# Transformer network with token-shifted windowed attention and gated feed-forward layers

A Trainium2 kernel in raw Bass, and a series of changes to it. Each change is traced through the code, then its result is given.

The network keeps its main activations, `X`, in SBUF and runs in stages, each of which opens one block with a queue per engine. In `ffn_stage` every compute engine walks the same list from `groups`: a prologue, then a `run` for each of the eight time steps of a layer and one more for the last MLP, in which projections, transposes, score quads and the MLP of the step before are interleaved. The two PSUM banks of `proj_ps` are shared by the q, k and v projections and by the `qt` and `kt` transposes, numbered by `proj_use`, and `wait_proj_bank` makes the tensor engine wait for the reader of the use two numbers back. Ordering between engines rests on `Count` semaphores, whose `at(g, k)` adds a starting credit to the expected increments.

## The inputs

The reference program's inputs, by name, type and shape:

~~~text
L0_attn_a_x: float32 [4, 1024, 128]
L0_attn_a_conv_w: float32 [128, 1, 4]
L0_attn_a_conv_b: float32 [128]
L0_attn_a_qk_w: float32 [256, 128]
L0_attn_a_v_w: float32 [256, 128]
L0_attn_a_g_w: float32 [256, 128]
L0_attn_a_g_b: float32 [256]
L0_attn_a_o_w: float32 [128, 256]
L0_attn_a_ln_g: float32 [128]
L0_attn_a_ln_b: float32 [128]
L0_attn_a_freqs: float32 [16, 16]
L0_attn_a_gamma: float32 [16, 1, 1]
L0_attn_b_Wq: float32 [128, 128]
L0_attn_b_Wk: float32 [128, 128]
L0_attn_b_Wv: float32 [128, 128]
L0_attn_b_Wo: float32 [128, 128]
L0_ffn_wqkv: float32 [2, 128, 1536]
L0_ffn_q_scale: float32 [2, 64]
L0_ffn_k_scale: float32 [2, 64]
L0_ffn_wo: float32 [2, 512, 128]
L0_ffn_ln_g: float32 [2, 128]
L0_ffn_ln_b: float32 [2, 128]
L0_ffn_w1: float32 [2, 128, 682]
L0_ffn_b1: float32 [2, 682]
L0_ffn_w2: float32 [2, 341, 128]
L0_ffn_b2: float32 [2, 128]
~~~

## The kernel

This version passes the check below. Parts that the changes do not touch are left out, as marked.

~~~python
import math
from contextlib import ExitStack
import concourse.bass as bass
from concourse import mybir
P = 128
NB, T = 4, 1024
NT = T // P
PAD = 4
EPS = 1e-5
F32 = mybir.dt.float32
BF16 = mybir.dt.bfloat16
ALU = mybir.AluOpType
ACT = mybir.ActivationFunctionType
AX_X = mybir.AxisListType.X
DEPTH = 2
NH, DH = 8, 64
INNER = NH * DH
NPAIR = NH // 2
WIN = 64
WK = P + WIN
HID_DIM = P * 4 * 2 // 3
NHC = 3
HC = -(-HID_DIM // NHC)
QUAD = 4
NQ = NH // QUAD
NSTEP = NB * NQ
LAG = 3
PR = 4
CT = 2
TABLES = CT + 1 + 10 * CT + 2
BH, BD = 16, 8
BG = 4
NG = NB * BH // BG
PARTS = 3
KS9 = PARTS * PARTS * BD
def hidden(j):
    return min(HC, HID_DIM - j * HC)
class Count:
    def __init__(self, sem, per, credit=0):
        self.sem, self.per, self.credit = sem, per, credit
    def at(self, g, k):
        return g * self.per + (self.credit + k)
def allocators(nc, ctx, prefix):
    def sb(name, shape, dt=F32):
        return ctx.enter_context(nc.sbuf_tensor(prefix + name, shape, dt))
    def ps(name, shape, dt=F32):
        return ctx.enter_context(nc.psum_tensor(prefix + name, shape, dt))
    def sem(name):
        return nc.alloc_semaphore(prefix + name)
    return sb, ps, sem
class Norm:
    N = 512
    def __init__(self, sb, sem, keep, chunks, banks, sq=None):
        self.keep, self.chunks, self.banks = keep, chunks, banks
        self.sq = sb("n_sq", [P, 2, self.N]) if sq is None else sq
        self.hc = sb("n_hc", [P, 2, self.N])
        self.rs = sb("n_rs", [P, 2, self.N])
# ... lines 58 to 111 left out
def ffn_stage(nc, d, keep, stage):
    X, ident = keep["X"], keep["ident"]
    with nc.cleanup_on_exit(), ExitStack() as ctx:
        sb, ps, sem = allocators(nc, ctx, f"ffn{stage}_")
        Y = sb("Y", [P, 2, NB, PAD + T])
        U = sb("U", [P, NB, PAD + T])
# ... lines 118 to 123 left out
        LG = sb("LG", [P, 1])
        LB = sb("LB", [P, 1])
        QS = sb("QS", [P, 2, DH])
# ... lines 127 to 130 left out
        RAW = sb("RAW", [P, 2, 2, NH, DH])
        SQ = sb("SQ", [P, 2, NH, DH])
        SS = sb("SS", [P, 2 * NH])
        SC = sb("SC", [P, 2, 2 * NH])
        RN = sb("RN", [P, 2, 2 * NH])
# ... lines 136 to 138 left out
        QK = sb("QK", [P, 2, NPAIR, P])
        QT = sb("QT", [P, 2, NPAIR, 2, P])
        KT = sb("KT", [P, NB, NPAIR, WK])
        Vcur = sb("Vcur", [P, NB, INNER])
        Voff = sb("Voff", [P, NB, INNER])
        NM = sb("NM", [P, PR, QUAD])
        DEN = sb("DEN", [P, PR, QUAD])
        RDEN = sb("RDEN", [P, PR, QUAD])
        PB = sb("PB", [P, PR, QUAD, P])
        PT = sb("PT", [P, 2, QUAD, P])
        OT = sb("OT", [P, NPAIR, NB, P])
        H2 = sb("H2", [P, NB, P])
        HN = sb("HN", [P, NB * P])
        AG = sb("AG", [HC, 2, NHC, NB * P])
        proj_ps = [ps(f"proj{i}", [P, 512]) for i in range(2)]
        score_ps = [ps(f"score{i}", [P, 512]) for i in range(2)]
        turn_ps = [ps(f"turn{i}", [P, 512]) for i in range(2)]
        mlp_ps = [ps(f"mlp{i}", [P, 512]) for i in range(2)]
        norm = Norm(sb, sem, keep, NB * T // Norm.N, [proj_ps[0], proj_ps[1], score_ps[0], score_ps[1]],
                    sq=T1[:, 0, :, :, :].rearrange("p c h k -> p c (h k)"))
        SQ2, HC2, RS = norm.rs[:, 1, :], norm.hc[:, 0, :], norm.rs[:, 0, :]
        s_const, s_w, s_zero, s_scaled, s_added = (sem(n) for n in ("const", "w", "zero", "scaled", "added"))
        s_half = sem("half")
        count = lambda name, per, credit=0: Count(sem(name), per, credit)
        h1_low, h1_high = count("h1_low", 1), count("h1_high", 1)
        qk_proj, v_proj = count("qk_proj", 2 * NB), count("v_proj", NB, 1)
        raw = count("raw", 2 * NB)
        sumsq, clamped, rnorm = count("sumsq", NB, 1), count("clamped", NB, 1), count("rnorm", NB, 2)
        roped, rope_sum, qk = count("roped", NB, 2), count("rope_sum", NB), count("qk", NB, 2)
        qk_turned = count("qk_turned", 2 * NB, 1)
        qt, kshift, kt = count("qt", NB, 2), count("kshift", NB), count("kt", NB, NB)
        vshift, v_ready = count("vshift", NB), count("v_ready", NB, NB)
        scores, negmax, probs = count("scores", NSTEP, NSTEP), count("negmax", NSTEP), count("probs", NSTEP, 2)
        rden, normed = count("rden", NSTEP), count("normed", NSTEP)
        p_turned, pt = count("p_turned", NSTEP, PR), count("pt", NSTEP)
        o, ot = count("o", NSTEP, NSTEP), count("ot", NSTEP, 2)
        MLP_MM = 3 + 2 * NHC + 1
        mlp_mm = count("mlp_mm", MLP_MM, MLP_MM)
        u, h2 = count("u", 1), count("h2", 1)
        centred, squared = count("centred", 1), count("squared", 1)
        lnvar, rstd, hn = count("lnvar", 1), count("rstd", 1), count("hn", 2)
        gate, value = count("gate", NHC, 1), count("value", NHC)
        gelu, hid, ynext = count("gelu", 1), count("hid", 1), count("ynext", 1, NT)
        PROJ_USE = [("q", 2), ("k", 2), ("v", 2), ("qt", 1), ("kt", 1)]
        def proj_use(kind, b):
            place = next(i for i, use in enumerate(PROJ_USE) if use[0] == kind)
            return len(PROJ_USE) * (b - PROJ_USE[place][1]) + place
        def proj_bank(kind, b):
            return proj_ps[proj_use(kind, b) % 2]
        def wait_proj_bank(pe, kind, b, g):
            step, place = divmod(proj_use(kind, b) - 2, len(PROJ_USE))
            was, ahead = PROJ_USE[place]
            c = step + ahead
            if was in "qk":
                pe.wait_ge(raw.sem, raw.at(g, 2 * c + 1 + "qk".index(was)))
            elif was == "v":
                pe.wait_ge(v_ready.sem, v_ready.at(g, c + 1))
            elif was == "qt":
                pe.wait_ge(qt.sem, qt.at(g, c + 1))
            else:
                pe.wait_ge(kt.sem, kt.at(g, c + 1))
        MLP_AT = {(1, 0): 0, (1, 1): 1, (2, 0): 2, (2, 1): 3, (3, 0): 4, (3, 1): 5}
        def groups(eng, enter, attention, quad, mlp):
            def run(g, t, l, now, before, ahead):
                for b in range(NB):
                    for r in range(NQ):
                        if now or NQ * b + r < LAG:
                            quad(NQ * b + r, g, t, now, before)
                        for name, to in (("proj", b + 2), ("turn", b + 1)) if r == 0 else ():
                            if to < NB and now:
                                alone = name == "turn" and b + 2 >= NB and not ahead
                                attention("turn_alone" if alone else name, to, g, t, l)
                            if to >= NB and ahead:
                                attention(name, to - NB, g + 1, t + 1, l)
                        if before and (b, r) in MLP_AT:
                            mlp(MLP_AT[b, r], g - 1, t - 1, l)
                    if b == 1 and ahead:
                        attention("h1", 0, g + 1, t + 1, l)
            with eng.Fori(0, DEPTH) as l:
                enter(l)
                g = l * NT
                attention("h1", 0, g, 0, l)
                attention("proj", 0, g, 0, l)
                attention("first", 0, g, 0, l)
                attention("proj", 1, g, 0, l)
                attention("turn", 0, g, 0, l)
                run(g, 0, l, True, False, True)
                with eng.Fori(1, NT - 1) as t:
                    run(l * NT + t, t, l, True, True, True)
                run(l * NT + NT - 1, NT - 1, l, True, True, False)
                run(l * NT + NT, NT, l, False, True, False)
        def cols(t, late=0):
            return bass.ds(t * P + (PAD - late), P)
        NLOAD = 2 + 5 * NHC + 5 + 2
        block = ctx.enter_context(nc.Block())
        @block.sync
        def _(sp):
            sp.dma_start(masks[:, :, :], d["band"]).then_inc(s_const, 16)
            sp.wait_ge(s_zero, 2)
            with sp.Fori(0, DEPTH) as l:
                sp.wait_ge(ynext.sem, l * NT + NT)
                def load(dst, src):
                    sp.dma_start(dst, src).then_inc(s_w, 16)
                load(Wqkv[:, :, :], d["wqkv"][bass.ds(l, 1), :, :].rearrange("a k (c n) -> k (a c) n", c=3))
                load(Wo[:, :, :], d["wo"][bass.ds(l, 1), :, :].rearrange("a (q k) n -> k (a q) n", k=P))
                for j in range(NHC):
                    n = hidden(j)
                    for h in range(2):
                        at = h * HID_DIM + j * HC
                        load(W1[:, h, j, 0:n], d["w1"][bass.ds(l, 1), :, at:at + n].rearrange("a k n -> k (a n)"))
                        load(B1[0:n, h, j:j + 1], d["b1"][bass.ds(l, 1), at:at + n].rearrange("a n -> n a"))
# ... lines 250 to 256 left out
                sp.wait_ge(s_scaled, 3 * l + 1)
                load(rope0[:, :, :, :], d["rope"][1])
        @block.tensor
        def _(pe):
            norm.tensor(pe, lambda c: X[:, c * 512:(c + 1) * 512])
            pe.wait_ge(s_const, 16)
            pe.sem_inc(scores.sem, scores.credit)
            pe.sem_inc(v_proj.sem, v_proj.credit)
            pe.sem_inc(qk_turned.sem, qk_turned.credit)
            pe.sem_inc(p_turned.sem, p_turned.credit)
            pe.sem_inc(o.sem, o.credit)
            pe.sem_inc(mlp_mm.sem, mlp_mm.credit)
            def enter(l):
                pe.wait_ge(s_w, l * (16 * NLOAD) + 16 * NLOAD)
            def attention(name, n, g, t, l):
                if name == "proj":
                    b = n
                    if b == 0:
                        pe.wait_ge(h1_low.sem, h1_low.at(g, 1))
                        pe.wait_ge(h1_high.sem, h1_high.at(g, 1))
                    for c, kind in enumerate("qkv"):
                        wait_proj_bank(pe, kind, b, g)
                        done = v_proj if kind == "v" else qk_proj
                        pe.matmul(proj_bank(kind, b)[:, :], H1[:, b, :], Wqkv[:, c, :], start=True, stop=True)\
                          .then_inc(done.sem, 1)
                if name == "first":
                    pe.wait_ge(raw.sem, raw.at(g, 2))
                    pe.wait_ge(v_ready.sem, v_ready.at(g, 1))
                if name in ("turn", "turn_alone"):
                    b = n
                    pe.wait_ge(qk.sem, qk.at(g, b + 1))
                    for c, kind in enumerate(("qt", "kt")):
                        if name == "turn":
                            wait_proj_bank(pe, kind, b, g)
                        else:
                            was = (kt, qt)[c]
                            pe.wait_ge(was.sem, was.at(g, b))
                        bank = proj_bank(kind, b)
                        for p in range(NPAIR):
                            last = pe.transpose(bank[:, p * P:(p + 1) * P], QK[:, c, p, :], ident[:, :])
                        last.then_inc(qk_turned.sem, 1)
            def quad(n, g, t, now, before):
                if now:
                    s, b, r = n, n // NQ, n % NQ
                    if r == 0:
                        pe.wait_ge(qt.sem, qt.at(g, b + 1))
                        pe.wait_ge(kt.sem, kt.at(g, b + 1))
                    pe.wait_ge(probs.sem, probs.at(g, s - 1))
                    bank = score_ps[s % 2]
                    mask = masks[:, bass.ds(t, 1), :].broadcast_to([P, QUAD, P])
                    pe.matmul(bank[:, :], keep["identb"][:, :], mask, start=True, stop=True)
                    for i in range(QUAD):
                        p, e = (r * QUAD + i) // 2, i % 2
                        for w in range(2):
                            rows = slice(w * WIN, (w + 1) * WIN)
                            last = pe.matmul(bank[rows, i * P:(i + 1) * P], QT[:, b % 2, p, e, rows],
                                             KT[:, b, p, w * WIN:w * WIN + P], start=False,
                                             stop=True, skip_group_check=True)
                    last.then_inc(scores.sem, 1)
                s = n - (LAG - 1)
                if now if s >= 0 else before:
                    pe.wait_ge(normed.sem, normed.at(g, s + 1))
                    pe.wait_ge(ot.sem, ot.at(g, s - 1))
                    for i in range(QUAD):
                        last = pe.transpose(turn_ps[s % 2][:, i * P:(i + 1) * P], PB[:, s % PR, i, :], ident[:, :])
                    last.then_inc(p_turned.sem, 1)
                s = n - LAG
                if now if s >= 0 else before:
                    b, r = s % NSTEP // NQ, s % NQ
                    pe.wait_ge(pt.sem, pt.at(g, s + 1))
                    if r == 0:
                        pe.wait_ge(v_ready.sem, v_ready.at(g, s // NQ + 1))
                    for i in range(QUAD):
                        head, e = r * QUAD + i, i % 2
                        for w, V in enumerate((Voff, Vcur)):
                            at = (i // 2) * P + w * WIN
                            last = pe.matmul(turn_ps[s % 2][e * DH:(e + 1) * DH, at:at + WIN],
                                             V[:, b, head * DH:(head + 1) * DH],
                                             PT[:, s % 2, i, w * WIN:(w + 1) * WIN], start=True, stop=True)
                    last.then_inc(o.sem, 1)
            def mlp(n, g, t, l):
                bank = mlp_ps
                if n == 0:
                    pe.wait_ge(ot.sem, ot.at(g, NSTEP))
                    pe.wait_ge(gate.sem, gate.at(g - 1, NHC))
                    for p in range(NPAIR):
                        last = pe.matmul(bank[0][:, :], Wo[:, p, :], OT[:, p, :, :], start=(p == 0),
                                         stop=(p == NPAIR - 1))
                    last.then_inc(mlp_mm.sem, 1)
                if n == 1:
                    pe.wait_ge(h2.sem, h2.at(g, 1))
                    pe.wait_ge(ynext.sem, ynext.at(g - 1, 1))
                    pe.matmul(bank[1][:, :], keep["centre"][:, :], H2[:, :, :], start=True, stop=True)\
                      .then_inc(mlp_mm.sem, 1)
                if n == 2:
                    pe.wait_ge(squared.sem, squared.at(g, 1))
                    pe.wait_ge(u.sem, u.at(g, 1))
                    pe.matmul(bank[0][:, :], keep["mean"][:, :], SQ2, start=True, stop=True)\
                      .then_inc(mlp_mm.sem, 1)
                if n in (3, 4):
                    for j in ((0,) if n == 3 else range(1, NHC)):
                        if j == 0:
                            pe.wait_ge(hn.sem, hn.at(g, 2))
                            pe.wait_ge(centred.sem, centred.at(g, 1))
                            pe.wait_ge(lnvar.sem, lnvar.at(g, 1))
                        else:
                            pe.wait_ge(value.sem, value.at(g, j))
                        pe.matmul(bank[1][0:HC, :], W1[:, 0, j, :], HN[:, :], start=True, stop=True)\
                          .then_inc(mlp_mm.sem, 1)
                        if j:
                            pe.wait_ge(gate.sem, gate.at(g, j))
                        pe.matmul(bank[0][0:HC, :], W1[:, 1, j, :], HN[:, :], start=True, stop=True)\
                          .then_inc(mlp_mm.sem, 1)
                if n == 5:
                    pe.wait_ge(hid.sem, hid.at(g, 1))
                    pe.wait_ge(value.sem, value.at(g, NHC))
                    for j in range(NHC):
                        last = pe.matmul(bank[1][:, :], W2[:, j, :], AG[:, 0, j, :], start=(j == 0),
                                         stop=(j == NHC - 1))
                    last.then_inc(mlp_mm.sem, 1)
            groups(pe, enter, attention, quad, mlp)
        @block.scalar
        def _(act):
            norm.scalar(act)
            act.sem_inc(qt.sem, qt.credit)
            act.sem_inc(v_ready.sem, v_ready.credit)
            act.sem_inc(probs.sem, probs.credit)
            act.sem_inc(ot.sem, ot.credit)
            act.wait_ge(norm.s_out, norm.chunks)
            act.wait_ge(s_zero, 5)
            def enter(l):
                act.wait_ge(s_w, l * (16 * NLOAD) + 16 * NLOAD)
            def attention(name, n, g, t, l):
                if name == "h1":
                    act.wait_ge(ynext.sem, ynext.at(g - NT, 1))
                    act.wait_ge(v_proj.sem, v_proj.at(g, 0))
                    act.activation(H1[64:P, :, :], Y[64:P, bass.ds(l, 1), :, cols(t, 1)]
                                   .rearrange("p a b c -> p (a b) c"), ACT.Copy).then_inc(h1_high.sem, 1)
                if name == "proj":
                    b = n
                    act.wait_ge(sumsq.sem, sumsq.at(g, b))
                    act.wait_ge(roped.sem, roped.at(g, b - 1))
                    for c in range(2):
                        act.wait_ge(qk_proj.sem, qk_proj.at(g, 2 * b + c + 1))
                        bank = proj_bank("qk"[c], b)[:, :].rearrange("p (h e) -> p h e", e=DH)
                        act.activation(SQ[:, c, :, :], bank, ACT.Square)
                        act.activation(RAW[:, b % 2, c, :, :], bank, ACT.Copy).then_inc(raw.sem, 1)
                    act.wait_ge(v_proj.sem, v_proj.at(g, b + 1))
                    act.wait_ge(vshift.sem, vshift.at(g, b + 1))
                    bank = proj_bank("v", b)
                    act.activation(Vcur[:, b, :], bank[:, :], ACT.Copy)
                    act.activation(Voff[WIN:P, b, :], bank[0:WIN, :], ACT.Copy).then_inc(v_ready.sem, 1)
                if name in ("turn", "turn_alone"):
                    b = n
                    act.wait_ge(qk_turned.sem, qk_turned.at(g, 2 * b + 1))
                    act.wait_ge(scores.sem, scores.at(g, NQ * (b - 1)))
                    bank = proj_bank("qt", b)[:, :].rearrange("p (q c) -> p q c", q=NPAIR)
                    act.activation(QT[0:DH, b % 2, :, 0, :], bank[0:DH], ACT.Copy)
                    act.activation(QT[DH:P, b % 2, :, 1, :], bank[DH:P], ACT.Copy).then_inc(qt.sem, 1)
            def quad(n, g, t, now, before):
                if now:
                    s = n
                    act.wait_ge(negmax.sem, negmax.at(g, s + 1))
                    act.wait_ge(p_turned.sem, p_turned.at(g, s - PR + 1))
                    for i in range(QUAD):
                        last = act.activation(PB[:, s % PR, i, :], score_ps[s % 2][:, i * P:(i + 1) * P],
                                              ACT.Exp, bias=NM[:, s % PR, i:i + 1],
                                              accum_out=DEN[:, s % PR, i:i + 1])
                    last.then_inc(probs.sem, 1)
                s = n - LAG
                if now if s >= 0 else before:
                    act.wait_ge(o.sem, o.at(g, s + 1))
                    if s == 0:
                        act.wait_ge(mlp_mm.sem, mlp_mm.at(g - 1, 1))
                    b, p = s % NSTEP // NQ, (s % NQ) * QUAD // 2
                    act.activation(OT[:, p:p + QUAD // 2, b, :],
                                   turn_ps[s % 2][:, 0:QUAD // 2 * P].rearrange("p (q c) -> p q c", c=P),
                                   ACT.Copy).then_inc(ot.sem, 1)
            def mlp(n, g, t, l):
                if n == 0:
                    act.wait_ge(u.sem, u.at(g, 1))
                    act.activation(H2[0:64, :, :], U[0:64, :, cols(t)], ACT.Copy)
                    act.activation(H2[64:P, :, :], U[64:P, :, cols(t, 1)], ACT.Copy).then_inc(h2.sem, 1)
                if n == 1:
                    act.wait_ge(centred.sem, centred.at(g, 1))
                    act.activation(SQ2, HC2, ACT.Square).then_inc(squared.sem, 1)
                if n == 2:
                    act.wait_ge(mlp_mm.sem, mlp_mm.at(g, 3))
                    act.activation(RS, mlp_ps[0][:, :], ACT.Ln, bias=keep["eps"][:, :]).then_inc(lnvar.sem, 1)
                    act.wait_ge(lnvar.sem, lnvar.at(g, 1))
                    act.activation(RS, RS, ACT.Exp, scale=-0.5).then_inc(rstd.sem, 1)
                if n in (3, 4):
                    for j in ((0,) if n == 3 else range(1, NHC)):
                        act.wait_ge(mlp_mm.sem, mlp_mm.at(g, 4 + 2 * j))
                        act.activation(AG[:, 0, j, :], mlp_ps[1][0:HC, :], ACT.Identity,
                                       bias=B1[:, 0, j:j + 1]).then_inc(value.sem, 1)
                if n == 4:
                    act.wait_ge(gate.sem, gate.at(g, NHC))
                    act.activation(AG[:, 1, :, :], AG[:, 1, :, :], ACT.Gelu).then_inc(gelu.sem, 1)
            groups(act, enter, attention, quad, mlp)
        @block.vector
        def _(dve):
# ... lines 459 to 467 left out
            def fill(c, hc, rs):
                b, half = c // 2, c % 2
                return dve.tensor_tensor(Y[:, 0, b, PAD + half * 512:PAD + (half + 1) * 512], hc, rs, ALU.mult)
            norm.vector(dve, fill)
            dve.wait_ge(s_zero, 6)
            dve.wait_ge(norm.s_out, norm.chunks)
            for c in (sumsq, clamped, roped, qk, kt, gate, ynext):
                dve.sem_inc(c.sem, c.credit)
            def enter(l):
                dve.wait_ge(s_w, l * (16 * NLOAD) + 16 * (NLOAD - 1))
                spread = lambda a: a.unsqueeze(1).broadcast_to([P, NT] + list(a.shape[1:]))
                dve.tensor_tensor(rope[:, 0, :, :, :], rope0[:, :, :, :], spread(QS[:, :, :]), ALU.mult)\
                   .then_inc(s_scaled, 1)
                dve.wait_ge(s_w, l * (16 * NLOAD) + 16 * NLOAD)
                for h in range(2):
                    a, b = slice(32 * h, 32 * h + 32), slice(32 - 32 * h, 64 - 32 * h)
                    dve.tensor_tensor(rope[:, 1, :, :, a], rope0[:, :, :, a], spread(QS[:, :, b]), ALU.mult)\
                       .then_inc(s_scaled, 1)
                dve.wait_ge(s_scaled, 3 * l + 3)
            def attention(name, n, g, t, l):
                if name == "h1":
                    dve.wait_ge(ynext.sem, ynext.at(g - NT, 1))
                    dve.wait_ge(v_proj.sem, v_proj.at(g, 0))
                    dve.tensor_copy(H1[0:64, :, :], Y[0:64, bass.ds(l, 1), :, cols(t)]
                                    .rearrange("p a b c -> p (a b) c")).then_inc(h1_low.sem, 1)
                if name == "proj":
                    b = n
                    dve.wait_ge(v_ready.sem, v_ready.at(g - 1, b + 1))
                    dve.wait_ge(o.sem, o.at(g - 1, NQ * (b + 1)))
                    dve.tensor_copy(Voff[0:WIN, b, :], Vcur[WIN:P, b, :]).then_inc(vshift.sem, 1)
                    dve.wait_ge(kt.sem, kt.at(g - 1, b + 1))
                    dve.wait_ge(scores.sem, scores.at(g - 1, NQ * (b + 1)))
                    dve.tensor_copy(KT[:, b, :, 0:WIN], KT[:, b, :, P:WK]).then_inc(kshift.sem, 1)
                    dve.wait_ge(raw.sem, raw.at(g, 2 * b + 2))
                    dve.wait_ge(clamped.sem, clamped.at(g, b))
                    dve.reduce_sum(SS[:, :], SQ[:, :, :, :].rearrange("p c h e -> p (c h) e"), AX_X)\
                       .then_inc(sumsq.sem, 1)
                    tab = lambda k: rope[:, k, bass.ds(t, 1), :, :].rearrange("p a c e -> p (a c) e")
                    spread = lambda a: a.unsqueeze(2).broadcast_to([P, 2, NH, a.shape[-1]])
                    dve.wait_ge(qk.sem, qk.at(g, b - 1))
                    dve.tensor_tensor(T1[:, b % 2, :, :, :], RAW[:, b % 2, :, :, :], spread(tab(0)), ALU.mult)
                    dve.wait_ge(sumsq.sem, sumsq.at(g, b + 1))
                    dve.wait_ge(rnorm.sem, rnorm.at(g, b - 1))
                    dve.tensor_scalar(SC[:, b % 2, :], SS[:, :], 1e-24, None, ALU.max).then_inc(clamped.sem, 1)
                    for h in range(2):
                        a, c = slice(32 * h, 32 * h + 32), slice(32 - 32 * h, 64 - 32 * h)
                        last = dve.tensor_tensor(T2[:, b % 2, :, :, a], RAW[:, b % 2, :, :, c],
                                                 spread(tab(1)[:, :, a]), ALU.mult)
                    last.then_inc(roped.sem, 1)
                if name in ("turn", "turn_alone"):
                    b = n
                    dve.wait_ge(rope_sum.sem, rope_sum.at(g, b + 1))
                    dve.wait_ge(rnorm.sem, rnorm.at(g, b + 1))
                    dve.wait_ge(qk_turned.sem, qk_turned.at(g, 2 * b))
                    dve.tensor_tensor(QK[:, :, :, :].rearrange("p c q (e k) -> p (c q e) k", k=DH),
                                      T1[:, b % 2, :, :, :].rearrange("p c h k -> p (c h) k"),
                                      RN[:, b % 2, :].unsqueeze(2).broadcast_to([P, 2 * NH, DH]), ALU.mult)\
                       .then_inc(qk.sem, 1)
                    dve.wait_ge(qk_turned.sem, qk_turned.at(g, 2 * b + 2))
                    dve.wait_ge(kshift.sem, kshift.at(g, b + 1))
                    dve.tensor_copy(KT[:, b, :, WIN:WK], proj_bank("kt", b)[:, :].rearrange("p (q c) -> p q c", q=NPAIR))\
                       .then_inc(kt.sem, 1)
            def quad(n, g, t, now, before):
                if now:
                    s = n
                    dve.wait_ge(scores.sem, scores.at(g, s + 1))
                    dve.tensor_reduce(NM[:, s % PR, :], score_ps[s % 2][:, :].rearrange("p (i k) -> p i k", i=QUAD),
                                      AX_X, ALU.max, negate=True).then_inc(negmax.sem, 1)
                s = n - 1
                if now if s >= 0 else before:
                    dve.wait_ge(probs.sem, probs.at(g, s + 1))
                    dve.reciprocal(RDEN[:, s % PR, :], DEN[:, s % PR, :]).then_inc(rden.sem, 1)
                s = n - (LAG - 1)
                if now if s >= 0 else before:
                    dve.wait_ge(p_turned.sem, p_turned.at(g, s + 1))
                    dve.tensor_copy(PT[:, s % 2, :, :].rearrange("p i k -> p (i k)"), turn_ps[s % 2][:, :])\
                       .then_inc(pt.sem, 1)
            def mlp(n, g, t, l):
                if n == 0:
                    dve.wait_ge(mlp_mm.sem, mlp_mm.at(g, 1))
                    dve.tensor_tensor(U[:, :, cols(t)], mlp_ps[0][:, :].rearrange("p (b c) -> p b c", b=NB),
                                      Y[:, bass.ds(l, 1), :, cols(t)].rearrange("p a b c -> p (a b) c"), ALU.add)\
                       .then_inc(u.sem, 1)
                if n == 1:
                    dve.wait_ge(mlp_mm.sem, mlp_mm.at(g, 2))
                    dve.tensor_copy(HC2, mlp_ps[1][:, :]).then_inc(centred.sem, 1)
                if n == 2:
                    dve.wait_ge(centred.sem, centred.at(g, 1))
                    dve.wait_ge(rstd.sem, rstd.at(g, 1))
                    dve.tensor_tensor(HN[:, :], HC2, RS, ALU.mult).then_inc(hn.sem, 1)
                    dve.wait_ge(hn.sem, hn.at(g, 1))
                    dve.tensor_scalar(HN[:, :], HN[:, :], LG[:, :], LB[:, :], ALU.mult, ALU.add)\
                       .then_inc(hn.sem, 1)
                if n in (3, 4):
                    for j in ((0,) if n == 3 else range(1, NHC)):
                        dve.wait_ge(mlp_mm.sem, mlp_mm.at(g, 5 + 2 * j))
                        dve.tensor_scalar(AG[:, 1, j, :], mlp_ps[0][0:HC, :], B1[:, 1, j:j + 1], None, ALU.add)\
                           .then_inc(gate.sem, 1)
                if n == 4:
                    dve.wait_ge(gelu.sem, gelu.at(g, 1))
                    dve.wait_ge(value.sem, value.at(g, NHC))
                    dve.tensor_tensor(AG[:, 0, :, :], AG[:, 0, :, :], AG[:, 1, :, :], ALU.mult).then_inc(hid.sem, 1)
                if n == 5:
                    other = l * -1 + 1
                    dve.wait_ge(mlp_mm.sem, mlp_mm.at(g, MLP_MM))
                    dve.scalar_tensor_tensor(
                        out=Y[:, bass.ds(other, 1), :, cols(t)].rearrange("p a b c -> p (a b) c"),
                        in0=mlp_ps[1][:, :].rearrange("p (b c) -> p b c", b=NB), scalar=B2[:, 0:1],
                        in1=U[:, :, cols(t)], op0=ALU.add, op1=ALU.add).then_inc(ynext.sem, 1)
            groups(dve, enter, attention, quad, mlp)
            dve.wait_ge(ynext.sem, ynext.at(DEPTH * NT - 1, 1))
            for b in range(NB):
# ... lines 580 to 583 left out
        def _(pool):
            pool.memset(mhalf[:, :], -0.5).then_inc(s_half, 1)
            pool.wait_ge(s_half, 1)
            pool.sem_inc(rnorm.sem, rnorm.credit)
            def attention(name, n, g, t, l):
                if name == "proj":
                    b = n
                    pool.wait_ge(clamped.sem, clamped.at(g, b + 1))
                    pool.tensor_tensor(RN[:, b % 2, :], SC[:, b % 2, :], mhalf[:, :], ALU.pow).then_inc(rnorm.sem, 1)
                    pool.wait_ge(roped.sem, roped.at(g, b + 1))
                    pool.tensor_tensor(T1[:, b % 2, :, :, :], T1[:, b % 2, :, :, :], T2[:, b % 2, :, :, :], ALU.add)\
                        .then_inc(rope_sum.sem, 1)
            def quad(n, g, t, now, before):
                s = n - 1
                if now if s >= 0 else before:
                    pool.wait_ge(rden.sem, rden.at(g, s + 1))
                    pool.tensor_tensor(PB[:, s % PR, :, :], PB[:, s % PR, :, :],
                                       RDEN[:, s % PR, :].unsqueeze(2).broadcast_to([P, QUAD, P]), ALU.mult)\
                        .then_inc(normed.sem, 1)
            groups(pool, lambda l: None, attention, quad, lambda *a: None)
def attn_a_stage(nc, d, keep):
    X, ident = keep["X"], keep["ident"]
    with nc.cleanup_on_exit(), ExitStack() as ctx:
        sb, ps, sem = allocators(nc, ctx, "attn_a_")
        XIN = sb("XIN", [P, NB * NT, P])
        XN = sb("XN", [P, NB, PAD + T])
# ... lines 610 to 624 left out
        XC = sb("XC", [P, T])
        SQ = sb("SQ", [P, T])
        RAW = sb("RAW", [P, T])
        RN = sb("RN", [P, T])
        Q = sb("Q", [P, PAD + T])
        A = sb("A", [P, T])
        G = sb("G", [P, T])
        M = sb("M", [P, T])
        OUT = sb("OUT", [P, CT, T])
# ... lines 634 to 648 left out
        NWA = 14
        block = ctx.enter_context(nc.Block())
        @block.sync
        def _(sp):
            for b in range(NB):
                sp.dma_start(XIN[:, b * NT:(b + 1) * NT, :], d["x"][b].rearrange("(t p) c -> p t c", p=P)).then_inc(s_x, 16)
            for n in ("ident", "centre", "mean", "eps", "identb"):
                sp.dma_start(keep[n][:, :], d[n]).then_inc(s_x, 16)
# ... lines 657 to 696 left out
            def product(banks, weights, source):
                for h in range(2):
                    last = pe.matmul(banks[h][:, :], weights, source[:, h * 512:(h + 1) * 512], start=True, stop=True)
                return last
# ... lines 701 to 728 left out
        def both(banks):
            return banks
# ... lines 731 to 742 left out
            def halves(dst, banks, func, **more):
                for h in range(2):
                    last = act.activation(dst[:, h * 512:(h + 1) * 512], banks[h][:, :], func, **more)
                return last
# ... lines 747 to 776 left out
        def _(dve):
# ... lines 778 to 780 left out
            def fill(c, hc, rs):
                b, half = c // 2, c % 2
                return dve.tensor_tensor(XN[:, b, PAD + half * 512:PAD + (half + 1) * 512], hc, rs, ALU.mult)
# ... lines 784 to 788 left out
            BIG = 1.5 * 2.0 ** 23
# ... lines 790 to 889 left out
def wait(eng, sem, value):
    if not isinstance(value, int) or value > 0:
        eng.wait_ge(sem, value)
def attn_b_stage(nc, d, keep):
    X = keep["X"]
    with nc.cleanup_on_exit(), ExitStack() as ctx:
        sb, ps, sem = allocators(nc, ctx, "attn_b_")
        XN = sb("XN", [P, NB, T])
        XB = sb("XB", [P, T])
        W = sb("W", [P, 4, P])
# ... lines 900 to 903 left out
        R = sb("R", [P, T])
        RP = sb("RP", [P, 2, PARTS, T], BF16)
        VB = sb("VB", [P, NG, NT, BG, BD + 1])
        VQ = sb("VQ", [P, BG, NT, BD + 1])
        QS = sb("QS", [KS9 + PARTS, BG, T], BF16)
        KS = sb("KS", [KS9 + PARTS, BG, T], BF16)
        ones = sb("ones", [PARTS, BG, T], BF16)
        NX = sb("NX", [P, 2, 2, NT])
        NM = sb("NM", [P, 2, NT])
        NP = sb("NP", [P, 2, PARTS, NT], BF16)
        NR = sb("NR", [P, 2, NT])
        zeros = sb("zeros", [P, NT])
        MT = sb("MT", [PARTS * NT, 2, P], BF16)
        PT = sb("PT", [P, 4, T])
        OS = sb("OS", [BD + 1, 2, T])
        OA = sb("OA", [P, 2, T])
        DA = sb("DA", [P, 2, T])
# ... lines 921 to 923 left out
        qk_dram = nc.dram_tensor("attn_b_qk_parts", (2, PARTS, NB * P, T), BF16, kind="Internal").ap()
        o_dram = nc.dram_tensor("attn_b_o", (NB * BH, BD + 1, T), F32, kind="Internal").ap()
# ... lines 926 to 933 left out
        UNITS = 13
        TURN = 3
# ... lines 936 to 945 left out
        CHUNKS = [(i, c) for i in reversed(range(NT)) for c in range(i // 4 + 1)]
        SLOTS = [1, 1, 1, 1, 1, 1, 2, 2, 2, 1]
        assert len(CHUNKS) == UNITS - 1 and sum(SLOTS) == UNITS
        def over_groups(eng, step, last=NG):
            for h in range(BG):
# ... lines 951 to 954 left out
        def over_sequences(eng, work):
            work(0)
            with eng.Fori(1, NB) as b:
                work(b)
        def chunk_keys(i, c):
            return c * 512, min((c + 1) * 512, (i + 1) * P)
        block = ctx.enter_context(nc.Block())
        @block.sync
        def _(sp):
# ... lines 964 to 987 left out
            for h in range(BG):
                load(0, h)
            def step(n, h, s1, turn, s2, ahead=True):
                k = (h - 1) % BG
                if turn:
                    sp.wait_ge(s1_read.sem, s1_read.at(n, UNITS * h + TURN + 1))
                    sp.dma_start(QS[KS9:KS9 + PARTS, k, :], MT[:, k % 2, :]).then_inc(s_rows[k], 16)
                if s2:
                    k = (h - 2) % BG
                    if ahead:
                        sp.wait_ge(s2_mm.sem, s2_mm.at(n, NT * (h - 1)))
                        load(n + (h - 2 - k) // BG + 1, k)
# ... lines 1000 to 1003 left out
            for h in range(BG):
                step(NG - 1, h, True, True, True, ahead=h < 2)
            step(NG, 0, False, True, True, ahead=False)
            step(NG, 1, False, False, True, ahead=False)
            for i in range(2):
                sp.wait_ge(s_stored[i], 16 * NG * BG // 2)
# ... lines 1010 to 1017 left out
        def _(pe):
# ... lines 1019 to 1037 left out
            def max_unit(n, h, u):
                i, c = CHUNKS[u if u < TURN else u - 1]
                lo, hi = chunk_keys(i, c)
                bank = s1_ps[(UNITS * h + u) % 2]
# ... lines 1042 to 1046 left out
                pe.matmul(bank[:, 0:hi - lo], QS[0:KS9, h, i * P:(i + 1) * P], KS[0:KS9, h, lo:hi],
                          start=not diagonal, stop=True, skip_group_check=True).then_inc(s1_mm.sem, 1)
            def turn_unit(n, h):
                bank = s1_ps[(UNITS * h + TURN) % 2]
# ... lines 1051 to 1068 left out
            def value_unit(n, h, j):
# ... lines 1070 to 1079 left out
                last.then_inc(pv.sem, 1)
            def step(n, h, s1, turn, s2):
                if s1:
                    pe.wait_ge(s_load[h], 96 * (n + 1))
# ... lines 1084 to 1087 left out
                for slot, units in enumerate(SLOTS):
                    if s2 and slot < NT:
                        exp_unit(n, h, slot)
                    for u in range(u, u + units):
                        if u == TURN:
                            if turn:
                                turn_unit(n, h)
                            elif s1:
# ... lines 1096 to 1099 left out
                    u += 1
                    if s2 and slot >= 2:
                        value_unit(n, h, slot - 2)
            over_groups(pe, step)
# ... lines 1104 to 1114 left out
        def _(act):
# ... lines 1116 to 1123 left out
            over_sequences(act, split)
            def step(n, h, s1, turn, s2):
                if not s2:
                    return
                def copy_out(half):
# ... lines 1129 to 1145 left out
        def _(dve):
# ... lines 1147 to 1182 left out
            dve.wait_ge(v_copied.sem, NB)
            def step(n, h, s1, turn, s2):
                if s1:
                    wait(dve, pv.sem, pv.at(n, NT * (h - 3)))
# ... lines 1187 to 1192 left out
                for u in range(UNITS):
                    bank = s1_ps[(UNITS * h + u) % 2]
                    if u == TURN:
                        if turn:
                            k = (h - 1) % BG
                            dve.wait_ge(s1_mm.sem, s1_mm.at(n, UNITS * h + u + 1))
# ... lines 1199 to 1204 left out
                    elif s1:
                        i, c = CHUNKS[u if u < TURN else u - 1]
                        lo, hi = chunk_keys(i, c)
                        dve.wait_ge(s1_mm.sem, s1_mm.at(n, UNITS * h + u + 1))
# ... lines 1209 to 1229 left out
        def _(pool):
            pool.memset(zeros[:, :], 0.0).then_inc(s_zeros, 1)
            pool.wait_ge(norm.s_out, norm.chunks)
            def fetch(b):
                wait(pool, v_mm.sem, v_mm.at(b, 0))
                pool.tensor_copy(XB[:, :], XN[:, bass.ds(b, 1), :].rearrange("p a t -> p (a t)")).then_inc(xb.sem, 1)
            over_sequences(pool, fetch)
            pool.wait_ge(s_zeros, 1)
            def step(n, h, s1, turn, s2):
                i = h % 2
                pool.wait_ge(maxima.sem, maxima.at(n, h + 1))
# ... lines 1241 to 1252 left out
def output_stage(nc, out, keep):
    X, ident = keep["X"], keep["ident"]
    with nc.cleanup_on_exit(), ExitStack() as ctx:
        sb, ps, sem = allocators(nc, ctx, "out_")
        O = sb("O", [P, NB * NT, P])
        bank = [ps(f"bank{i}", [P, 512]) for i in range(4)]
        s_turned, s_copied, s_stored = sem("turned"), sem("copied"), sem("stored")
        N = NB * NT // 4
# ... lines 1261 to 1271 left out
        def _(dve):
            for n in range(N):
                dve.wait_ge(s_turned, n + 1)
                dve.tensor_copy(O[:, 4 * n:4 * n + 4, :].rearrange("p t c -> p (t c)"), bank[n % 4][:, :])\
                   .then_inc(s_copied, 1)
# ... lines 1277 to 1284 left out
def network(nc, d, out):
    part = lambda name: {k[len(name) + 1:]: v for k, v in d.items() if k.startswith(name + "_")}
    shared = part("shared")
    with ExitStack() as ctx:
        sb = lambda name, shape, dt=F32: ctx.enter_context(nc.sbuf_tensor(name, shape, dt))
# ... lines 1290 to 1296 left out
def causal_masks(np):
    low = np.tril(np.ones((P, P), bool))
    return np.where(np.stack([low, low.T], 1), 0.0, -3e38)
# ... lines 1300 to 1317 left out
def rope_tables(np):
# ... lines 1319 to 1321 left out
    angle = np.tile(np.repeat(angle, 2, 0), (BH, 1))
# ... lines 1323 to 1326 left out
def kernel(**inputs):
# ... lines 1328 to 1372 left out
    for name, value in arrays.items():
        feeds[f"in_{name}_dram"] = np.ascontiguousarray(value)
        d[name] = nc.dram_tensor(f"in_{name}_dram", value.shape, mybir.dt.from_np(value.dtype),
                                 kind="ExternalInput").ap()
    out = nc.dram_tensor("out_0_dram", (NB, T, P), F32, kind="ExternalOutput").ap()
    network(nc, d, out)
    return run_bass_kernel_spmd(nc, [feeds], core_ids=[0]).results[0]["out_0_dram"]
~~~

## The check

Each version is built for the chip and then run in the instruction-level simulator with its race detector on. The run must end, and the outputs must be finite and agree with the reference within bounds. A version can fail by a data race (a PSUM bank conflict among them), a semaphore race, a deadlock, NaN or inf, wrong values, a read of memory that it has not written, or a refusal by the build. The simulator fills memory that was never written with NaN and refuses most reads of bytes that still belong to an earlier tile.

## Change 1, to the kernel above

~~~diff
--- before.py
+++ after.py
@@ -166,7 +166,7 @@
         sumsq, clamped, rnorm = count("sumsq", NB, 1), count("clamped", NB, 1), count("rnorm", NB, 2)
         roped, rope_sum, qk = count("roped", NB, 2), count("rope_sum", NB), count("qk", NB, 2)
         qk_turned = count("qk_turned", 2 * NB, 1)
-        qt, kshift, kt = count("qt", NB, 2), count("kshift", NB), count("kt", NB, NB)
+        qt, kshift, kt = count("qt", NB, 1), count("kshift", NB), count("kt", NB, NB)
         vshift, v_ready = count("vshift", NB), count("v_ready", NB, NB)
         scores, negmax, probs = count("scores", NSTEP, NSTEP), count("negmax", NSTEP), count("probs", NSTEP, 2)
         rden, normed = count("rden", NSTEP), count("normed", NSTEP)
@@ -179,7 +179,7 @@
         lnvar, rstd, hn = count("lnvar", 1), count("rstd", 1), count("hn", 2)
         gate, value = count("gate", NHC, 1), count("value", NHC)
         gelu, hid, ynext = count("gelu", 1), count("hid", 1), count("ynext", 1, NT)
-        PROJ_USE = [("q", 2), ("k", 2), ("v", 2), ("qt", 1), ("kt", 1)]
+        PROJ_USE = [("qt", 1), ("kt", 1), ("q", 2), ("k", 2), ("v", 2)]
         def proj_use(kind, b):
             place = next(i for i, use in enumerate(PROJ_USE) if use[0] == kind)
             return len(PROJ_USE) * (b - PROJ_USE[place][1]) + place
@@ -201,27 +201,25 @@
         def groups(eng, enter, attention, quad, mlp):
             def run(g, t, l, now, before, ahead):
                 for b in range(NB):
+                    if b == 2 and ahead:
+                        attention("h1", 0, g + 1, t + 1, l)
                     for r in range(NQ):
                         if now or NQ * b + r < LAG:
                             quad(NQ * b + r, g, t, now, before)
-                        for name, to in (("proj", b + 2), ("turn", b + 1)) if r == 0 else ():
-                            if to < NB and now:
-                                alone = name == "turn" and b + 2 >= NB and not ahead
-                                attention("turn_alone" if alone else name, to, g, t, l)
-                            if to >= NB and ahead:
-                                attention(name, to - NB, g + 1, t + 1, l)
+                        name, to = (("turn", b + 1), ("proj", b + 2))[r]
+                        if to < NB and now:
+                            attention(name, to, g, t, l)
+                        if to >= NB and ahead:
+                            attention(name, to - NB, g + 1, t + 1, l)
                         if before and (b, r) in MLP_AT:
                             mlp(MLP_AT[b, r], g - 1, t - 1, l)
-                    if b == 1 and ahead:
-                        attention("h1", 0, g + 1, t + 1, l)
             with eng.Fori(0, DEPTH) as l:
                 enter(l)
                 g = l * NT
                 attention("h1", 0, g, 0, l)
                 attention("proj", 0, g, 0, l)
-                attention("first", 0, g, 0, l)
+                attention("turn", 0, g, 0, l)
                 attention("proj", 1, g, 0, l)
-                attention("turn", 0, g, 0, l)
                 run(g, 0, l, True, False, True)
                 with eng.Fori(1, NT - 1) as t:
                     run(l * NT + t, t, l, True, True, True)
@@ -279,18 +277,11 @@
                         done = v_proj if kind == "v" else qk_proj
                         pe.matmul(proj_bank(kind, b)[:, :], H1[:, b, :], Wqkv[:, c, :], start=True, stop=True)\
                           .then_inc(done.sem, 1)
-                if name == "first":
-                    pe.wait_ge(raw.sem, raw.at(g, 2))
-                    pe.wait_ge(v_ready.sem, v_ready.at(g, 1))
-                if name in ("turn", "turn_alone"):
+                if name == "turn":
                     b = n
                     pe.wait_ge(qk.sem, qk.at(g, b + 1))
                     for c, kind in enumerate(("qt", "kt")):
-                        if name == "turn":
-                            wait_proj_bank(pe, kind, b, g)
-                        else:
-                            was = (kt, qt)[c]
-                            pe.wait_ge(was.sem, was.at(g, b))
+                        wait_proj_bank(pe, kind, b, g)
                         bank = proj_bank(kind, b)
                         for p in range(NPAIR):
                             last = pe.transpose(bank[:, p * P:(p + 1) * P], QK[:, c, p, :], ident[:, :])
@@ -406,7 +397,7 @@
                     bank = proj_bank("v", b)
                     act.activation(Vcur[:, b, :], bank[:, :], ACT.Copy)
                     act.activation(Voff[WIN:P, b, :], bank[0:WIN, :], ACT.Copy).then_inc(v_ready.sem, 1)
-                if name in ("turn", "turn_alone"):
+                if name == "turn":
                     b = n
                     act.wait_ge(qk_turned.sem, qk_turned.at(g, 2 * b + 1))
                     act.wait_ge(scores.sem, scores.at(g, NQ * (b - 1)))
@@ -514,7 +505,7 @@
                         last = dve.tensor_tensor(T2[:, b % 2, :, :, a], RAW[:, b % 2, :, :, c],
                                                  spread(tab(1)[:, :, a]), ALU.mult)
                     last.then_inc(roped.sem, 1)
-                if name in ("turn", "turn_alone"):
+                if name == "turn":
                     b = n
                     dve.wait_ge(rope_sum.sem, rope_sum.at(g, b + 1))
                     dve.wait_ge(rnorm.sem, rnorm.at(g, b + 1))
~~~

The change puts `qt` and `kt` first in `PROJ_USE`, gives each `r` one call (`turn`, then `proj`), drops `first` and `turn_alone`, and lowers the `qt` credit to 1. Two things are to be checked: whether `wait_proj_bank` names the last reader of each `proj_ps` bank in prologue, loop and final `run`, and whether no engine waits in the new order on work queued behind that wait.

With the list starting at `("qt", 1)`, `proj_use` numbers the prologue as q0, k0, v0 = -8 to -6, `turn` 0 = -5, -4 and `proj` 1 = -3 to -1. `run` continues with `turn` 1 = 0, 1 and `proj` 2 = 2 to 4. No number is skipped, so the use two back is the bank's last user: q and k of batch b wait for `qt` and `kt` of b - 1, v for `raw` of q, `qt` for `raw` of k, `kt` for `v_ready`. In the `run` of the last time step, `turn` 3 is 10, 11 behind k3, v3 at 8, 9. At g = 0, q0 waits for 1, which the credit supplies.

All compute engines walk one list. `turn` b follows `proj` b, `proj` b follows `turn` b - 1, and quad 2b follows `turn` b. `proj` 0 of the next step needs `o` of quad 4 and stands after quad 5; `h1` needs the v matmul of `proj` 3, issued at `b == 1`. Inside a call the chains run one way, such as `qk`, `qk_turned`, `qt`. No wait points at later work.

Verdict: it passes the check.

Result: the version passed the check.

## Change 2, to the kernel above

~~~diff
--- before.py
+++ after.py
@@ -166,7 +166,7 @@
         sumsq, clamped, rnorm = count("sumsq", NB, 1), count("clamped", NB, 1), count("rnorm", NB, 2)
         roped, rope_sum, qk = count("roped", NB, 2), count("rope_sum", NB), count("qk", NB, 2)
         qk_turned = count("qk_turned", 2 * NB, 1)
-        qt, kshift, kt = count("qt", NB, 2), count("kshift", NB), count("kt", NB, NB)
+        qt, kshift, kt = count("qt", NB, 1), count("kshift", NB), count("kt", NB, NB)
         vshift, v_ready = count("vshift", NB), count("v_ready", NB, NB)
         scores, negmax, probs = count("scores", NSTEP, NSTEP), count("negmax", NSTEP), count("probs", NSTEP, 2)
         rden, normed = count("rden", NSTEP), count("normed", NSTEP)
~~~

The change lowers the starting credit of the `qt` counter from 2 to 1 and leaves every wait and increment as written. Two things are to be checked: whether the smallest `qt.at` value that `wait_proj_bank` forms, for `q` of batch 0, is still a valid wait that can be met, and whether every wait on `qt` still stands for the same copy into `QT`.

For `q` of batch 0 `proj_use` is -10, so `wait_proj_bank` looks at -12; `divmod(-12, 5)` is (-3, 3), which names `qt` with c = -2. The wait is `qt.at(g, -1)` = 4g + credit - 1. With credit 1 it is 0 at g = 0, and no count lies below 0. No `qt` copy has used the bank by then, and the matmul also stands behind `h1_low.at(g, 1)` and `h1_high.at(g, 1)`, whose copies follow the DVE and ACT waits on `norm.s_out`. At g = 8 the value is 32, which is the credit plus 31 of the 32 copies of the first layer.

ACT raises `qt` by `qt.credit` once and by 1 per `turn`. After n copies it holds n + credit, so `qt.at(g, k)` asks for 4g + k copies whatever the credit is. All waits use `at`: `c + 1` in `wait_proj_bank`, `b + 1` in `quad`, `was.at(g, b)` in `turn_alone`. For instance `q` of batch 2 looks at use -2 and still awaits the step's first copy into `QT`.

Verdict: it passes the check.

Result: the version passed the check.

## Change 3, to the kernel above

~~~diff
--- before.py
+++ after.py
@@ -219,7 +219,6 @@
                 g = l * NT
                 attention("h1", 0, g, 0, l)
                 attention("proj", 0, g, 0, l)
-                attention("first", 0, g, 0, l)
                 attention("proj", 1, g, 0, l)
                 attention("turn", 0, g, 0, l)
                 run(g, 0, l, True, False, True)
~~~

The change removes the prologue's `attention("first", ...)` call, and with it the tensor engine's waits on `raw` and `v_ready` between `proj` 0 and `proj` 1. Two things are to be checked: whether the `k` matmul of batch 1 waits until `v` of batch 0 is copied from its bank, and whether the `q` matmul of batch 1 waits until `k` of batch 0 is read.

`proj_use("k", 1)` is -4 and `proj_use("v", 0)` is -8, both `proj_ps[0]`. For that k matmul `wait_proj_bank` looks at use -6, which is `kt` with c = -1, so the wait is `kt.at(0, 0)` = 4. DVE's starting credit alone is 4. Nothing there holds the matmul until ACT has copied v into `Vcur` and `Voff`.

`proj_use("q", 1)` is -5 and `proj_use("k", 0)` is -9, both `proj_ps[1]`. The wait looks at use -7, `qt` with c = -1, hence `qt.at(0, 0)` = 2, again only the credit. The last thing the tensor engine learned of ACT is `raw` >= 1, awaited before v of batch 0, and that covers only q. ACT then squares k of batch 0 from bank 1 into `SQ[:, 1]` while the q matmul of batch 1 may already write that bank. In `enumerate("qkv")` q stands before k, so this conflict is met first. The Trainium skill's PSUM page says the hardware does not arbitrate such a pair: the access collides and `SQ` and `RAW` can take wrong data.

Verdict: it fails with a data race.

Result: the version failed with a data race.

~~~text
PsumBankConflict: PSUM bank conflict (core 0): Activation READ(ffn0_proj1) and the earlier PE WRITE(ffn0_proj1) both use PSUM bank 1, partitions 0-31, and nothing orders them: the earlier instruction is PE instruction #164 and engine Activation is only synchronized with PE instructions through #162. Two engines may not access one 2048-byte PSUM bank within the same 32-partition quadrant at the same time, reads included and whether or not their bytes overlap (here partitions 0-127 on PE and 0-127 on Activation): the bank is one single-ported RAM per partition and the hardware does not arbitrate. On trn2 the NEFF runs to completion and NRT reports TRAINIUM_NC_ERROR_TYPE_PSUM_COLLISION (NRT_EXEC_COMPLETED_WITH_ERR, code 1004), a colliding read can return corrupted data and a colliding Activation or DVE write is mostly dropped; measured for every pairing of a PE write, an Activation read or write and a DVE read or write in one block, clean across quadrants and across banks. Order the two with a semaphore wait, or put them on different banks. (neuron-cc's scheduler fences such pairs, in a pass concourse does not run; Tile serializes the accesses to each PSUM bank.)
[cut]
~~~
